# A change to a kernel

A Trainium2 kernel in raw Bass. Each change is traced through the code before it is run; then its result is given, and at the end why.

## The reference

~~~python
import numpy as np
import jax
import jax.numpy as jnp
def _softmax(x, axis=-1):
    return jax.nn.softmax(x, axis=axis)
def _gelu(x):
    return jax.nn.gelu(x, approximate=True)
def _silu(x):
    return jax.nn.silu(x)
def _sigmoid(x):
    return jax.nn.sigmoid(x)
def _layernorm(x, axis=-1, eps=1e-05):
    m = jnp.mean(x, axis=axis, keepdims=True)
    v = jnp.var(x, axis=axis, keepdims=True)
    return (x - m) / jnp.sqrt(v + eps)
def _scatter_add(tgt, idx, src, axis=0):
    return tgt.at[idx].add(src)
def _segment_sum(src, seg, n):
    return jax.ops.segment_sum(src, seg, n)
kernel_name = 'mk_adj_preln_d1_adj_r2_48ab88'
def setup_inputs(seed: int=0):
    np.random.seed(seed)
    _w = jnp.asarray
    def _rec_inputs():
        import jax
        import jax.numpy as jnp
        _gk = jax.random.key(seed)
        x = -0.0005207 + 1.001 * jax.random.normal(jax.random.fold_in(_gk, 1), (8192, 128), jnp.float32)
        _w = (1.0 + jnp.arange(8192, dtype=jnp.float32)) ** (-0.5)
        _w = _w / _w.mean()
        _pij = jnp.clip(0.00195312 * _w[:, None] * _w[None, :], 0.0, 1.0)
        _a = jax.random.uniform(jax.random.fold_in(_gk, 2), (8192, 8192)) < _pij
        adj = _a.astype(jnp.int32)
        return (x, adj)
    x, adj = _rec_inputs()
    def _L0_gnn_setup():
        import jax, jax.numpy as jnp
        import numpy as np
        ALPHA = 0.2
        NEG_INF = -9000000000000000.0
        key = jax.random.key(seed)
        k1, k2, k3, k4 = jax.random.split(key, 4)
        N, F_in, F_out = (4096, 128, 128)
        x = jax.random.normal(k1, (N, F_in), dtype=jnp.float32)
        adj = jax.random.randint(k2, (N, N), 0, 2, dtype=jnp.int32)
        W = jax.random.normal(k3, (F_in, F_out), dtype=jnp.float32) * (1.0 / np.sqrt(F_in))
        a = jax.random.normal(k4, (2 * F_out, 1), dtype=jnp.float32) * 0.05
        return {'x': x, 'adj': adj, 'W': W, 'a': a}
    _L0_gnn_all = _L0_gnn_setup()
    _L0_gnn_in = {k: v for k, v in _L0_gnn_all.items() if k in ('W', 'a')}
    del _L0_gnn_all
    return {'x': x, 'adj': adj, 'L0_gnn_W': _L0_gnn_in['W'], 'L0_gnn_a': _L0_gnn_in['a']}
def reference(x, adj, L0_gnn_W, L0_gnn_a):
    import jax
    import jax.numpy as jnp
    def _L0_gnn_ref(x, adj, W, a):
        import jax, jax.numpy as jnp
        import numpy as np
        ALPHA = 0.2
        NEG_INF = -9000000000000000.0
        h = x @ W
        F_out = h.shape[1]
        a1 = a[:F_out, 0]
        a2 = a[F_out:, 0]
        s1 = h @ a1
        s2 = h @ a2
        e = jax.nn.leaky_relu(s1[:, None] + s2[None, :], negative_slope=ALPHA)
        scores = jnp.where(adj > 0, e, NEG_INF)
        attention = jax.nn.softmax(scores, axis=1)
        h_prime = attention @ h
        return jax.nn.elu(h_prime)
    h = jnp.maximum(_layernorm(x, axis=-1), 0.0)
    x = x + _L0_gnn_ref(h, adj, L0_gnn_W, L0_gnn_a)
    return x
_drawn_inputs = setup_inputs
def setup_inputs(seed=0):
    import zlib
    import numpy as np
    out = dict(_drawn_inputs(seed))
    spreads = {}
    factors = {}
    for name, (base, spread) in spreads.items():
        noise = np.random.default_rng([zlib.crc32(name.encode()), seed]).standard_normal(out[name].shape)
        drawn = base * np.exp(spread * noise) if base else spread * noise
        out[name] = jnp.asarray(drawn.astype(out[name].dtype))
    for name, factor in factors.items():
        out[name] = (out[name] * factor).astype(out[name].dtype)
    return out
~~~

## The kernel

This version passes the check below. Parts that the changes do not touch are left out, as marked.

~~~python
import concourse.bass as bass
from concourse import mybir
from contextlib import ExitStack
dt = mybir.dt
ALU = mybir.AluOpType
ACT = mybir.ActivationFunctionType
AX = mybir.AxisListType
ALPHA = 0.2
EPS = 1e-5
TWO, SIGN = 0x40, 0x80
EDGE = TWO | SIGN
TWO4, SIGN4 = TWO * 0x01010101, SIGN * 0x01010101
FP16_TOP = 32768.0
def build(nc, x, adj, W, a, out):
    N, F = x.shape
    P = 128
    NB = N // P
    NQ = 4
    QC = N // NQ
    NH = 2
    CC = QC // NH
    NS = 4
    NT = CC // 128
    NK = 4
    NJ = NH * NT * NK
    NI = NB // 2
    CH = 2 * NH
    R = F + 1
    UW = 2 * R + 6
    CW = CC // 4
    G = NJ // NK
    XP = 4
    GP = G // XP
# ... lines 34 to 39 left out
    with ctx:
        def sb(name, shape, d):
            return ctx.enter_context(nc.sbuf_tensor(name, shape, d))
        def bank(name):
            return ctx.enter_context(nc.psum_tensor(name, [P, 512], f32))
        def sem(name):
            return ctx.enter_context(nc.semaphore(name))
# ... lines 47 to 52 left out
        s2row = sb("s2row", [P, QC], f32)
# ... lines 54 to 58 left out
        h_bound = sb("h_bound", [P, 1], f32)
        mean_h = sb("mean_h", [P, F], f32)
# ... lines 61 to 66 left out
        ident = sb("ident", [P, P], f32)
        w_sb = sb("w_sb", [P, F], f32)
# ... lines 69 to 73 left out
        small = sb("small", [P, 20], f32)
        hn_t_high = sb("hn_t_high", [P, G // 2, NK * P], f32)
        bexp = sb("bexp", [P, 2, NJ], f32)
        bscaled = sb("bscaled", [P, 2, NJ], f32)
# ... lines 78 to 95 left out
        UVR = len(uv32)
        fallback, y, ymin, yexp, positive, xres, result = [
            hn[:, i // 2, 2 * (i % 2):2 * (i % 2) + 2, :] for i in range(7)]
        early = uv_flat[:, low_start - N:low_start].bitcast(f32)
        sel = early[:, 0:NQ * P].rearrange("p (g q a) -> p g q a", g=NQ, q=NQ)
        ln = early[:, NQ * P:NQ * P + 8 * NB].rearrange("p (i b) -> p i b", b=NB)
        stats = early[:, NQ * P + 8 * NB:NQ * P + 14 * NB].rearrange("p (b i) -> p b i", i=6)
        s_turned = early[:, NQ * P + 14 * NB:NQ * P + (14 + 8 * XP) * NB].rearrange("p (j a) -> p j a", a=32)
        s1_turned, s2_turned = s_turned[:, :, 0], s_turned[:, :, 16]
        later = NQ * P + (14 + 8 * XP) * NB
        w_t, w_sq, colmean_rep, ones = [early[:, later + P * i:later + P * (i + 1)] for i in range(4)]
        sums = uv_more[:, :, :, :].rearrange("p w k f -> p (w k f)")[:, 0:2 * R]\
            .rearrange("p (i c) -> p i c", c=R)
        edge_words = [edge[:, h, :].bitcast(u32) for h in range(NH)]
        code_words = [code[:, h, :].bitcast(u32) for h in range(NH)]
        acc_plus = [bank(f"acc_plus{i}") for i in range(2)]
        acc_minus = [bank(f"acc_minus{i}") for i in range(2)]
# ... lines 113 to 116 left out
        mean_ps = acc_minus[1][:, 0:F]
        max_ps = acc_minus[1][:, F:2 * F]
        s1b_ps = acc_minus[1][:, 512 - NS * NB:512]
        HB = 4
# ... lines 121 to 126 left out
        ident_ready = sem("ident_ready")
        ones_ready = sem("ones_ready")
        weights_step = sem("weights_step")
# ... lines 130 to 144 left out
        s2row_mm = sem("s2row_mm")
        s2_copied = sem("s2_copied")
# ... lines 147 to 150 left out
        s2max_ready = sem("s2max_ready")
        bexp_ready = sem("bexp_ready")
        aexp_ready = sem("aexp_ready")
        mean_step = sem("mean_step")
        mean_mm = sem("mean_mm")
        max_mm = sem("max_mm")
        rstd_ready = sem("rstd_ready")
        s_turned_parts = sem("s_turned_parts")
        bscaled_ready = sem("bscaled_ready")
        den_high = sem("den_high")
        den_low = sem("den_low")
        h_mm = sem("h_mm")
        uv32_ready = sem("uv32_ready")
        high_ready = sem("high_ready")
        low_pool = sem("low_pool")
        low_dve = sem("low_dve")
        edge_dve = sem("edge_dve")
        signs_ready = sem("signs_ready")
        s1_fetched = sem("s1_fetched")
        code_ready = sem("code_ready")
        code_turned = sem("code_turned")
# ... lines 172 to 176 left out
        sums_ready = sem("sums_ready")
        finish_step = sem("finish_step")
        elu_exp = sem("elu_exp")
        xres_landed = sem("xres_landed")
        result_ready = sem("result_ready")
        result_stored = sem("result_stored")
        FINISH_STEPS, HALF_STEPS = 9, 8
        POOL_GROUPS = (1, 3, 5, 7, 9, 11, 13, 15)
        DVE_EVACS = (4, 8, 9, 10, 11, 12, 13, 14, 15)
        LOW_DVE = (0, 14, 15)
        block = ctx.enter_context(nc.Block())
        def parity(n, q):
            return q % 2 if isinstance(n, int) and n == 0 else q // NH
        def half(n, q):
            return q // 2 if isinstance(n, int) and n == 0 else q % NH
        def load_first(eng, q):
            for s in range(NS):
                for g in range(NQ):
                    eng.dma_start(raw_slot[q][32 * g:32 * g + 32, s, :],
                                  adj_view[g, q % 2, s // 2, s % 2, 0, :, :, CC * (q // 2):CC * (q // 2 + 1)])\
                        .then_inc(adj_landed[q], 16)
        def load_rows(eng, n, q, landed):
            for s in range(2):
                for g in (0, 2, 1, 3):
                    eng.dma_start(raw_rows[q][32 * g:32 * g + 32, s, :],
                                  adj_view[g, q // 2, q % 2, s, n, :, :, :]).then_inc(landed, 16)
        def load_xres(eng, n):
            for s in range(NS):
                eng.dma_start(xres[32 * s:32 * s + 32, :, :], x_tiles[n, s // 2, s % 2, :, :, :, :])\
                    .then_inc(xres_landed, 16)
        def store_result(eng, n):
            for s in range(NS):
                eng.dma_start(out_tiles[n, s // 2, s % 2, :, :, :, :], result[32 * s:32 * s + 32, :, :])\
                    .then_inc(result_stored, 16)
        def store_half(eng, par, parts):
            for s in parts:
                eng.dma_start(out_tiles[NI - 1, s // 2, s % 2, :, :, par, :], result[32 * s:32 * s + 32, par, :])\
                    .then_inc(result_stored, 16)
        def load_x(eng, i, quarters, landed):
            for g in quarters:
                eng.dma_start(x_sb[:, i, g, :, :], x_quarters[g, :, i, :, :])\
                    .then_inc(landed, 16)
        def by_set(gr):
            return hn_t_parts[gr // GP].rearrange("f t (k n) -> f k t n", k=NK)[:, gr % GP, :, :]\
                .rearrange("f t (g b) -> f t g b", g=NQ)
        def by_node(bank_):
            return bank_[:, :].rearrange("f (g t b) -> f t g b", g=NQ, t=NK)
        def by_quarter(row, parts):
            return row.rearrange("p (g t) -> p g t", g=NQ)[:, :, NK * XP * parts[0]:NK * XP * (parts[-1] + 1)]
        def pool_groups(gr):
            return len([g for g in POOL_GROUPS if g <= gr])
        def wait_normalised(eng, gr):
            eng.wait_ge(hn_act, gr + 1 - pool_groups(gr))
            if pool_groups(gr):
                eng.wait_ge(hn_pool, pool_groups(gr))
        def evacs_dve(gr):
            return len([g for g in DVE_EVACS if g <= gr])
        def wait_evacuated(eng, gr):
            if evacs_dve(gr):
                eng.wait_ge(evac_dve, evacs_dve(gr))
            if gr + 1 > evacs_dve(gr):
                eng.wait_ge(evac_act, gr + 1 - evacs_dve(gr))
        def lows_dve(gr):
            return len([g for g in LOW_DVE if g <= gr])
        def lows_pool(gr):
            return 2 * (gr + 1) - lows_dve(gr)
        def den_columns(h, column):
            sets = slice(NJ // NH * h, NJ // NH * (h + 1))
            return uv[:, sets, :].rearrange("p j (w c) -> p j w c", c=UW)[:, :, :, column]
        def den_values(h):
            return bexp[:, :, NJ // NH * h:NJ // NH * (h + 1)].rearrange("p w j -> p j w")
        def low_part(eng, gr, w):
            lo = uv[:, NK * gr:NK * gr + NK, UW * w + R:UW * w + R + F]
            hi = uv[:, NK * gr:NK * gr + NK, UW * w:UW * w + F]
            return eng.tensor_tensor(lo, uv32[gr % UVR][w], hi, ALU.subtract)
        @block.sync
        def _(sp):
            for g in range(NQ):
                load_x(sp, 0, (g,), x_started[g])
            sp.dma_start(w_sb[:, :], W).then_inc(w_landed, 16)
            for i in range(2):
                sp.dma_start(a_sb[:, i:i + 1], a[i * F:(i + 1) * F, :]).then_inc(w_landed, 16)
            for g in range(NQ):
                load_x(sp, 1, (g,), x_followed[g])
            for i in range(2, XP):
                load_x(sp, i, range(NQ), x_landed[i])
            for q in range(CH):
                load_first(sp, q)
            for q in range(CH):
                sp.wait_ge(edge_dve, q + 1)
                load_rows(sp, 1, q, adj_landed[q])
            sp.wait_ge(low_pool, lows_pool(G - 1))
            sp.wait_ge(low_dve, lows_dve(G - 1))
            load_xres(sp, 0)
            with sp.Fori(2, NI) as n:
                sp.wait_ge(result_ready, n - 1)
                store_result(sp, n - 2)
                load_xres(sp, n - 1)
            sp.wait_ge(result_ready, NI - 1)
            store_result(sp, NI - 2)
            load_xres(sp, NI - 1)
            sp.wait_ge(result_ready, NI)
            store_half(sp, 0, range(NS))
            sp.wait_ge(result_ready, NI + 1)
            store_half(sp, 1, (0, 1))
            sp.wait_ge(result_stored, 16 * NS * (NI + 1))
        @block.gpsimd
        def _(pool):
            pool.memset(ident[:, :], 0.0).then_inc(ident_ready, 1)
            pool.wait_ge(ident_ready, 1)
            pool.affine_select(out=ident[:, :], in_=ident[:, :], compare_op=ALU.not_equal, fill=1.0,
                               base=0, pattern=[[-1, P]], channel_multiplier=1).then_inc(ident_ready, 1)
            pool.wait_ge(ident_ready, 2)
            for g in range(NQ):
                for q in range(NQ):
                    pool.tensor_copy(sel[:, g, q, :].rearrange("p (e l) -> p e l", l=4),
                                     ident[:, 32 * g:32 * g + 32].rearrange("p (l e) -> p e l", l=4))\
                        .then_inc(ident_ready, 1)
            for gr in POOL_GROUPS:
                pool.wait_ge(rstd_ready, gr // GP + 1)
                if gr >= 4:
                    pool.wait_ge(turned, gr - 3)
                for g in range(NQ):
                    b = NQ * gr + g
                    ins = pool.tensor_scalar(hn[:, gr % 4, g, :], x_sb[:, gr // GP, g, gr % GP, :], ln[:, 7, b:b + 1],
                                             ln[:, 3, b:b + 1], ALU.mult, ALU.add)
                ins.then_inc(hn_pool, 1)
            def refill(n, q):
                pool.wait_ge(edge_dve, CH * n + q - CH + 1)
                load_rows(pool, n, q, adj_landed_pool[q])
            def den_lows(h):
                pool.wait_ge(den_high, h + 1)
                pool.tensor_tensor(den_columns(h, R + F), den_values(h), den_columns(h, F), ALU.subtract)\
                    .then_inc(den_low, 1)
            for gr in range(G):
                if gr % NT == 0:
                    den_lows(gr // NT)
                for w in range(1 if gr in LOW_DVE else 2):
                    pool.wait_ge(high_ready, 2 * gr + w + 1)
                    low_part(pool, gr, w).then_inc(low_pool, 1)
            with pool.Fori(2, NI) as n:
                for q in range(CH):
                    refill(n, q)
        @block.scalar
        def _(act):
            def signs(n, q, groups):
                c = CH * n + q
                h, slot = half(n, q), q % 2
                looped = not isinstance(n, int)
                if groups[0] == 0 and (looped or c >= 2):
                    act.wait_ge(code_turned, c - 1)
                    if looped and q % NH == 0:
                        act.wait_ge(s1_fetched, 2 * n - 3 + parity(n, q))
                for s in groups:
                    bias = s1_now[:, parity(n, q), s:s + 1] if looped else s1bias_at(n, q, s)
                    act.activation(code[:, slot, s * CC:(s + 1) * CC], s2row[:, h * CC:(h + 1) * CC],
                                   ACT.Sign, bias=bias).then_inc(signs_ready, 1)
            def fetch_s1(n, par):
                act.activation(s1_now[:, par:par + 1, :], s1bias[:, bass.ds(2 * n + par, 1), :], ACT.Copy)\
                    .then_inc(s1_fetched, 1)
            def chunk(n, q):
                signs(n, q, range(NS))
            def s1bias_at(n, q, s):
                b = 2 * n + parity(n, q)
                return s1bias[:, bass.ds(b, 1), s:s + 1].rearrange("p b s -> p (b s)")
            def scale_plus(pair, par):
                first = isinstance(pair, int) and pair == 0
                act.wait_ge(chunk_summed, CH * pair + (3 + par if first else NH * par + NH))
                act.wait_ge(pair_factors, pair + 1)
                act.activation(scaled_plus[:, par, :], acc_plus[par][:, 0:2 * R], ACT.Copy,
                               scale=a_now[:, par:par + 1]).then_inc(plus_scaled, 1)
            def fetch_factors(pair):
                act.activation(a_now[:, :], a_plus[:, bass.ds(2 * pair, 2)], ACT.Copy)\
                    .then_inc(pair_factors, 1)
            def elu_exponential(pair):
                act.wait_ge(finish_step, FINISH_STEPS * pair + 8)
                act.activation(yexp[:, :, :], ymin[:, :, :], ACT.Exp).then_inc(elu_exp, 1)
            def last_exponential(par):
                act.wait_ge(finish_step, FINISH_STEPS * (NI - 1) + HALF_STEPS * par + 7)
                act.activation(yexp[:, par, :], ymin[:, par, :], ACT.Exp).then_inc(elu_exp, 1)
            def root(i):
                part = slice(i * NB // XP, (i + 1) * NB // XP)
                act.wait_ge(var_ready, i + 1)
                act.activation(ln[:, 2, part], ln[:, 1, part], ACT.Sqrt).then_inc(root_ready, 1)
            def normalise(gr):
                act.wait_ge(rstd_ready, gr // GP + 1)
                if gr >= 4:
                    act.wait_ge(turned, gr - 3)
                for g in range(NQ):
                    b = NQ * gr + g
                    ins = act.activation(hn[:, gr % 4, g, :], x_sb[:, gr // GP, g, gr % GP, :], ACT.Identity,
                                         scale=ln[:, 7, b:b + 1], bias=ln[:, 3, b:b + 1])
                ins.then_inc(hn_act, 1)
            def evacuate(gr):
                act.wait_ge(turned, gr + 1)
                act.activation(by_set(gr), by_node(work[gr % 4]), ACT.Relu,
                               accum_out=colsum[:, gr:gr + 1]).then_inc(evac_act, 1)
            def s2_rows(i):
                act.wait_ge(s2row_mm, i + 1)
                act.activation(s2row[:, 512 * i:512 * (i + 1)].rearrange("p (m b k) -> p m b k", k=NK, b=32),
                               s2row_ps[:, :].rearrange("p (m k b) -> p m b k", k=NK, b=32),
                               ACT.Copy).then_inc(s2_copied, 1)
            def spread_wa():
                act.wait_ge(pe_weights, 3)
                act.activation(wa_rep[:, 0:32].rearrange("p (i o) -> p i o", i=2),
                               misc_ps[:, 128:130].rearrange("p (i o) -> p i o", o=1).to_broadcast([P, 2, 16]),
                               ACT.Copy).then_inc(wa_ready, 1)
                act.activation(wa_rep[:, 32:64], misc_ps[:, 129:130].to_broadcast([P, 32]), ACT.Copy)\
                    .then_inc(wa_ready, 1)
# ... lines 386 to 402 left out
            root(3)
            act.wait_ge(weights_step, 3)
            act.activation(small[:, 3:4], small[:, 2:3], ACT.Sqrt, scale=float(F)).then_inc(bound_root, 1)
            normalise(10)
            normalise(12)
            normalise(14)
            act.wait_ge(minus_one, 1)
            act.activation(small[:, 11:12], small[:, 7:8], ACT.Exp)
            s2_rows(1)
            act.wait_ge(s1bias_ready, 1)
            act.wait_ge(s2_copied, 2)
            signs(0, 0, (0, 1, 2, 3))
            def den_highs(h):
                act.wait_ge(bexp_ready, 3)
                act.activation(den_columns(h, F), den_values(h), ACT.Copy).then_inc(den_high, 1)
            def s1_columns():
                act.wait_ge(s1bias_ready, 2)
                for s in range(NS):
                    rows = slice(32 * s, 32 * s + 32)
                    ins = act.activation(s1col[rows, :], s1bias[rows, :, s], ACT.Copy)
                ins.then_inc(s1col_ready, 1)
            def row_factors():
                act.wait_ge(s1col_ready, 1)
                for i in range(2):
                    act.activation(zmax[:, i, :], s1col[:, :], ACT.Relu, scale=(2 * i - 1) * (1.0 - ALPHA),
                                   bias=small[:, 18 + i:19 + i]).then_inc(zmax_ready, 1)
                act.wait_ge(zmax_ready, 2)
                act.activation(a_plus[:, :], zmax[:, 0, :], ACT.Exp, scale=-1.0).then_inc(aexp_ready, 1)
                act.activation(a_minus[:, :], zmax[:, 1, :], ACT.Exp, scale=-1.0).then_inc(aexp_ready, 1)
            def high_parts(gr):
                for w in range(2):
                    act.wait_ge(uv32_ready, 2 * gr + w + 1)
                    act.activation(uv[:, NK * gr:NK * gr + NK, UW * w:UW * w + F],
                                   uv32[gr % UVR][w], ACT.Copy).then_inc(high_ready, 1)
            act.wait_ge(s_turned_parts, XP)
            act.wait_ge(s2_step, 2)
            act.activation(bexp[:, 0, :], s2_turned, ACT.Exp, bias=small[:, 16:17]).then_inc(bexp_ready, 1)
            act.activation(bexp[:, 1, :], s2_turned, ACT.Exp, bias=small[:, 17:18],
                           scale=ALPHA).then_inc(bexp_ready, 1)
            act.wait_ge(weights_step, 6)
            act.wait_ge(bexp_ready, 2)
            act.activation(bscaled[:, :, :], bexp[:, :, :], ACT.Copy, scale=small[:, 8:9]).then_inc(bscaled_ready, 1)
            act.wait_ge(bscaled_ready, 1)
            act.activation(bexp[:, :, :], bexp[:, :, :], ACT.Copy, scale=FP16_TOP).then_inc(bexp_ready, 1)
            den_highs(0)
            high_parts(0)
            s2_rows(2)
            signs(0, 1, (0,))
            high_parts(1)
            signs(0, 1, (1,))
            high_parts(2)
            s2_rows(3)
            signs(0, 1, (2, 3))
            high_parts(3)
            high_parts(4)
            signs(0, 2, (0,))
            high_parts(5)
            signs(0, 2, (1, 2))
            high_parts(6)
            signs(0, 2, (3,))
            high_parts(7)
            act.wait_ge(h_mm, G // 2)
# ... lines 465 to 492 left out
            def iteration(n):
                fetch_factors(n - 1)
                scale_plus(n - 1, 0)
                fetch_s1(n, 0)
                chunk(n, 0)
                chunk(n, 1)
                fetch_s1(n, 1)
                chunk(n, 2)
                scale_plus(n - 1, 1)
                chunk(n, 3)
                elu_exponential(n - 1)
# ... lines 504 to 506 left out
            fetch_factors(NI - 1)
            scale_plus(NI - 1, 0)
            last_exponential(0)
            scale_plus(NI - 1, 1)
            last_exponential(1)
            act.wait_ge(result_ready, NI + 1)
            store_half(act, 1, (2, 3))
        @block.vector
        def _(dve):
            dve.memset(ones[:, :], 1.0).then_inc(ones_ready, 1)
            dve.memset(small[:, 7:8], -1.0).then_inc(minus_one, 1)
            for i, factor in enumerate((-1.0, -ALPHA, ALPHA - 1.0, 1.0 - ALPHA)):
                dve.memset(small[:, 12 + i:13 + i], factor).then_inc(minus_one, 1)
            step = [0]
            taken = [0] * (XP + 1)
            def statistics(i, count):
                for k in range(taken[i], min(taken[i] + count, NQ * GP) if i < XP else 0):
                    g, m = k // GP, k % GP
                    if i < 2 and m == 0:
                        dve.wait_ge((x_started, x_followed)[i][g], 16)
                    elif i >= 2 and k == 0:
                        dve.wait_ge(x_landed[i], 16 * NQ)
                    dve.bn_stats(stats[:, NQ * (GP * i + m) + g, :], x_sb[:, i, g, m, :]).then_inc(stats_taken, 1)
                    taken[i] = k + 1
            def after(ins, ahead, count=1):
                step[0] += 1
                ins.then_inc(stats_step, 1)
                statistics(ahead, count)
                dve.wait_ge(stats_step, step[0])
            def variances(i):
# ... lines 537 to 548 left out
                dve.scalar_tensor_tensor(ln[:, 1, part], ln[:, 5, part], 1.0 / F, ln[:, 6, part],
                                         ALU.mult, ALU.add).then_inc(var_ready, 1)
                statistics(ahead, 3)
            def inverse_roots(i):
# ... lines 553 to 561 left out
                dve.scalar_tensor_tensor(ln[:, 3, part], ln[:, 0, part], -0.5, ln[:, 7, part],
                                         ALU.mult, ALU.mult).then_inc(rstd_ready, 1)
            def evacuate(groups):
                for gr in groups:
                    dve.wait_ge(turned, gr + 1)
                    dve.tensor_scalar(by_set(gr), by_node(work[gr % 4]), 0.0, None, ALU.max, ALU.add,
                                      accum_out=colsum[:, gr:gr + 1]).then_inc(evac_dve, 1)
            def weights():
                dve.wait_ge(w_landed, 48)
                dve.tensor_tensor(w_sq, w_sb[:, :], w_sb[:, :], ALU.mult).then_inc(weights_step, 1)
                dve.wait_ge(pe_weights, 1)
                dve.tensor_copy(w_t, misc_ps[:, 0:F]).then_inc(weights_step, 1)
            def weights_largest():
                dve.wait_ge(pe_weights, 3)
                dve.wait_ge(wa_ready, 2)
                dve.reduce_max(small[:, 2:3], misc_ps[:, 256:256 + F], AX.X).then_inc(weights_step, 1)
            def bound():
                dve.wait_ge(bound_root, 1)
                dve.tensor_scalar(h_bound[:, :], small[:, 3:4], 1e-30, None, ALU.max).then_inc(weights_step, 1)
                dve.wait_ge(weights_step, 4)
                dve.reciprocal(small[:, 6:7], h_bound[:, :]).then_inc(weights_step, 1)
                dve.wait_ge(weights_step, 5)
                dve.tensor_scalar(small[:, 8:9], small[:, 6:7], FP16_TOP, None, ALU.mult).then_inc(weights_step, 1)
            def s1_copy(parts):
                dve.wait_ge(s1_spread_mm, 2 if parts[0] else 1)
                dve.tensor_copy(by_quarter(s1bias[:, :, :].rearrange("p b s -> p (b s)"), parts),
                                by_quarter(s1b_ps, parts)).then_inc(s1bias_ready, 1)
            def s2_largest():
                dve.wait_ge(s_turned_parts, XP)
                dve.reduce_max(small[:, 0:1], s2_turned, AX.X).then_inc(s2_step, 1)
            def s2_shifts():
                dve.wait_ge(max_mm, 1)
                dve.reduce_max(small[:, 1:2], max_ps, AX.X).then_inc(s2max_ready, 1)
                dve.wait_ge(s2max_ready, 1)
                dve.wait_ge(minus_one, 5)
                dve.tensor_scalar(small[:, 16:20], small[:, 12:16], small[:, 1:2], None, ALU.mult).then_inc(s2_step, 1)
            def s_turn(i):
                dve.wait_ge(s_mm, i + 1)
                dve.transpose(s_turned[:, 16 * i:16 * (i + 1), :],
                              s_ps[i % 2][:, :].rearrange("p (j b) -> p j b", b=32))\
                    .then_inc(s_turned_parts, 1)
            def first_edges(q, parts=1, part=0):
                dve.wait_ge(adj_landed[q], 256)
                if q >= 2:
                    dve.wait_ge(code_ready, q - 1)
                columns = slice(NS * CC // parts * part, NS * CC // parts * (part + 1))
                ins = dve.tensor_scalar(edge[:, q % 2, columns],
                                        raw_slot[q].rearrange("p s c -> p (s c)")[:, columns],
                                        0.0, float(EDGE), ALU.is_gt, ALU.mult)
                if part == parts - 1:
                    ins.then_inc(edge_dve, 1)
            def edges(n, par, slots=(0, 1)):
                for s2 in slots:
                    q = 2 * par + s2
                    if isinstance(n, int) and n == 1:
                        dve.wait_ge(adj_landed[q], 384)
                    else:
                        dve.wait_ge(adj_landed_pool[q], 128 * n - 128)
                    if s2 == 0:
                        dve.wait_ge(code_ready, CH * n + 2 * par)
                    dve.tensor_scalar(edge[:, :, 2 * s2 * CC:(2 * s2 + 2) * CC].rearrange("p h (s c) -> p s h c", c=CC),
                                      raw_rows[q].rearrange("p s (h c) -> p s h c", c=CC),
                                      0.0, float(EDGE), ALU.is_gt, ALU.mult).then_inc(edge_dve, 1)
            def codes(n, q):
                c = CH * n + q
                slot = q % 2
                dve.wait_ge(edge_dve, c + 1 if isinstance(n, int) and n == 0 else CH * n + q // 2 * 2 + 2)
                dve.wait_ge(signs_ready, NS * c + NS)
                dve.scalar_tensor_tensor(code_words[slot], code_words[slot], TWO4, edge_words[slot],
                                         ALU.bitwise_xor, ALU.bitwise_and).then_inc(code_ready, 1)
            def masks(n, q, first=False):
                c = CH * n + q
                slot = q % 2
                dve.wait_ge(code_ready, c + 1)
                if not first:
                    dve.wait_ge(chunk_summed, c - 1)
                dve.transpose(plus[:, slot, :].rearrange("p (t s a) -> p s t a", s=NS, a=32),
                              code_words[slot].rearrange("p (s t b) -> p s t b", s=NS, b=32))\
                    .then_inc(code_turned, 1)
                dve.wait_ge(code_turned, c + 1)
                dve.tensor_scalar(minus[:, slot, :], plus[:, slot, :], SIGN4, 1,
                                  ALU.bitwise_and, ALU.logical_shift_right).then_inc(masks_ready, 1)
            def chunk(n, q):
                codes(n, q)
                masks(n, q)
            def add_minus(b, par):
                dve.wait_ge(plus_scaled, b + 1)
                dve.scalar_tensor_tensor(both[:, par, :], acc_minus[par][:, 0:2 * R], a_minus[:, bass.ds(b, 1)],
                                         scaled_plus[:, par, :], ALU.mult, ALU.add).then_inc(both_added, 1)
                dve.wait_ge(both_added, b + 1)
                dve.tensor_tensor(sums[:, par, :], both[:, par, 0:R], both[:, par, R:2 * R],
                                  ALU.add).then_inc(sums_ready, 1)
# ... lines 654 to 686 left out
            def finish_last(par):
# ... lines 688 to 705 left out
                dve.wait_ge(finish_step, base + 6)
                dve.tensor_scalar(ymin[:, par, :], y[:, par, :], 0.0, None, ALU.min).then_inc(finish_step, 1)
                if par == 0:
                    dve.wait_ge(xres_landed, 16 * NS * NI)
                    dve.wait_ge(result_stored, 16 * NS * (NI - 1))
                dve.scalar_tensor_tensor(positive[:, par, :], y[:, par, :], 0.0, xres[:, par, :],
                                         ALU.max, ALU.add).then_inc(finish_step, 1)
                dve.wait_ge(finish_step, base + 8)
                dve.wait_ge(elu_exp, NI + par)
                dve.scalar_tensor_tensor(result[:, par, :], yexp[:, par, :], -1.0, positive[:, par, :],
                                         ALU.add, ALU.add).then_inc(result_ready, 1)
            def column_means():
                wait_evacuated(dve, G - 1)
                dve.reduce_sum(colmean[:, :], colsum[:, :], AX.X).then_inc(mean_step, 1)
                dve.wait_ge(mean_step, 1)
                dve.tensor_scalar(colmean_rep, ones[:, :], colmean[:, :], 1.0 / N,
                                  ALU.mult, ALU.mult).then_inc(mean_step, 1)
            variances(0)
            inverse_roots(0)
# ... lines 725 to 735 left out
            evacuate((9,))
            first_edges(0, 2, 0)
            evacuate((10,))
            evacuate((11,))
            s_turn(1)
            evacuate((12,))
            evacuate((13,))
            bound()
            s1_copy((0,))
            evacuate((14,))
            evacuate((15,))
            first_edges(0, 2, 1)
            s_turn(2)
            s_turn(3)
            s2_largest()
            column_means()
            s2_shifts()
            def scaled_factors(gr):
                dve.wait_ge(h_mm, gr + 1)
                if gr >= UVR:
                    dve.wait_ge(low_pool, lows_pool(gr - UVR))
                    dve.wait_ge(low_dve, lows_dve(gr - UVR))
                h4 = work[gr % HB][:, :].rearrange("p (k f) -> p k f", k=NK)
                for w in range(2):
                    factor = bscaled[:, w, NK * gr:NK * gr + NK].rearrange("p (k o) -> p k o", o=1)\
                        .to_broadcast([P, NK, F])
                    dve.tensor_tensor(uv32[gr % UVR][w], h4, factor, ALU.mult).then_inc(uv32_ready, 1)
            def low(gr):
                dve.wait_ge(high_ready, 2 * gr + 2)
                low_part(dve, gr, 1).then_inc(low_dve, 1)
            dve.wait_ge(bscaled_ready, 1)
            scaled_factors(0)
            codes(0, 0)
            masks(0, 0, first=True)
            s1_copy((1, 2, 3))
            low(0)
            scaled_factors(1)
            scaled_factors(2)
            first_edges(1)
            scaled_factors(3)
            dve.wait_ge(mean_mm, 1)
            dve.tensor_copy(mean_h[:, :], mean_ps).then_inc(mean_step, 1)
            codes(0, 1)
            scaled_factors(4)
            masks(0, 1, first=True)
            scaled_factors(5)
            scaled_factors(6)
            first_edges(2)
            scaled_factors(7)
            scaled_factors(8)
            codes(0, 2)
            scaled_factors(9)
            masks(0, 2)
            first_edges(3)
            scaled_factors(10)
            scaled_factors(11)
            scaled_factors(12)
            codes(0, 3)
            scaled_factors(13)
            masks(0, 3)
            scaled_factors(14)
            scaled_factors(15)
            low(14)
            edges(1, 0, (0,))
# ... lines 800 to 826 left out
        def _(pe):
            pe.wait_ge(w_landed, 48)
            pe.wait_ge(ident_ready, 2)
            pe.transpose(misc_ps[:, 0:F], w_sb[:, :], ident[:, :]).then_inc(pe_weights, 1)
            pe.wait_ge(weights_step, 2)
            pe.matmul(misc_ps[:, 256:256 + F], ones[:, :], w_sq, start=True, stop=True)\
                .then_inc(pe_weights, 1)
            pe.matmul(misc_ps[:, 128:130], w_t, a_sb[:, :], start=True, stop=True).then_inc(pe_weights, 1)
            def sets_of(i):
                part = hn_t_low if i < 2 else hn_t_high[:, :, :]
                sets = part.rearrange("f m (k g b) -> f g (m k) b", k=NK, g=NQ)
                return sets[:, :, NK * GP * (i % 2):NK * GP * (i % 2 + 1), :]
            def s_along(i):
                wait_evacuated(pe, GP * i + GP - 1)
                pe.wait_ge(wa_ready, 2)
                if i >= 2:
                    pe.wait_ge(s_turned_parts, i - 1)
                for g in range(NQ):
                    ins = pe.matmul(s_ps[i % 2][32 * g:32 * g + 32, :], wa_rep[:, 0:32], sets_of(i)[:, g, :, :],
                                    start=True, stop=True)
                ins.then_inc(s_mm, 1)
            def s2row_along(i):
                if i:
                    pe.wait_ge(s2_copied, i)
                for g in range(NQ):
                    ins = pe.matmul(s2row_ps[32 * g:32 * g + 32, :], wa_rep[:, 32:64], sets_of(i)[:, g, :, :],
                                    start=True, stop=True)
                ins.then_inc(s2row_mm, 1)
            def s1_spread(parts):
                pe.wait_ge(s_turned_parts, parts[-1] + 1)
                if parts[0]:
                    pe.wait_ge(s2max_ready, 1)
                pe.wait_ge(ident_ready, 2 + NQ * NQ)
                turned_parts = s1_turned[:, 4 * NS * parts[0]:4 * NS * (parts[-1] + 1)]
                for g in range(NQ):
                    ins = pe.matmul(by_quarter(s1b_ps, parts)[:, g, :], sel[:, g, :, :].rearrange("p q a -> p (q a)"),
                                    turned_parts.rearrange("p (t s r) -> p t r s", s=NS, r=2), start=True, stop=True)
                ins.then_inc(s1_spread_mm, 1)
            def largest_spread():
                pe.wait_ge(s2_step, 1)
                pe.wait_ge(s1bias_ready, 1)
                pe.matmul(max_ps, small[:, 0:1].to_broadcast([P, P]), ident[:, :], start=True, stop=True)\
                    .then_inc(max_mm, 1)
            def h_group(gr):
                if gr >= HB:
                    pe.wait_ge(uv32_ready, 2 * (gr - HB) + 2)
                for k in range(NK):
                    ins = pe.matmul(work[gr % HB][:, P * k:P * (k + 1)], hn_t[gr][:, P * k:P * (k + 1)],
                                    w_sb[:, :], start=True, stop=True)
                ins.then_inc(h_mm, 1)
            for gr in range(G):
# ... lines 878 to 890 left out
                if gr == 13:
                    pe.wait_ge(weights_step, 3)
                    s1_spread((0,))
            s_along(2)
            s_along(3)
            h_group(0)
            largest_spread()
            h_group(1)
            s2row_along(2)
            s1_spread((1, 2, 3))
            h_group(2)
            h_group(3)
            plus8 = [plus[:, i, :].bitcast(dt.float8e4).rearrange("p (t i k) -> p t k i", t=NT, k=NK)
                     for i in range(2)]
            minus8 = [minus[:, i, :].bitcast(dt.float8e4).rearrange("p (t i k) -> p t k i", t=NT, k=NK)
                      for i in range(2)]
            def products(par, slot, gr):
                for k in range(NK):
                    j = NK * gr + k
                    ends = dict(start=(j == 0), stop=(j == NJ - 1))
                    pe.matmul(acc_plus[par][:, 0:2 * R], plus8[slot][:, gr % NT, k, :], uv[:, j, 0:2 * R], **ends)
                    ins = pe.matmul(acc_minus[par][:, 0:2 * R], minus8[slot][:, gr % NT, k, :],
                                    uv[:, j, UW:UW + 2 * R], **ends)
                return ins
            def chunk(n, q):
                pe.wait_ge(masks_ready, CH * n + q + 1)
                pe.ldweights(uv[:, 0, 0:P], tile_position=(0, 0))
                for t in range(NT):
                    ins = products(q // NH, q % 2, NT * (q % NH) + t)
                ins.then_inc(chunk_summed, 1)
            BEHIND = 4
            def first_products(par, gr):
                pe.wait_ge(low_pool, lows_pool(gr))
                pe.wait_ge(low_dve, lows_dve(gr))
                if gr % NT == 0:
                    pe.wait_ge(den_low, gr // NT + 1)
                    pe.wait_ge(masks_ready, 2 * (gr // NT) + par + 1)
                ins = products(par, par, gr)
                if gr % NT == NT - 1:
                    ins.then_inc(chunk_summed, 1)
            def first_half(gr):
                h_group(gr + HB)
                first_products(0, gr)
            first_half(0)
            pe.wait_ge(mean_step, 2)
            pe.wait_ge(s1bias_ready, 2)
            pe.matmul(mean_ps, colmean_rep, w_sb[:, :], start=True, stop=True).then_inc(mean_mm, 1)
            first_half(1)
            s2row_along(3)
            for gr in range(2, BEHIND):
                first_half(gr)
            pe.wait_ge(mean_step, 3)
            pe.wait_ge(s2_copied, XP)
            for gr in range(BEHIND, NT):
                first_half(gr)
# ... lines 946 to 954 left out
            with pe.Fori(1, NI) as n:
                for q in range(CH):
                    if q % NH == 0:
                        pe.wait_ge(both_added, 2 * n + q // NH - 1)
                    chunk(n, q)
_INS = ['x', 'adj', 'L0_gnn_W', 'L0_gnn_a']
def kernel(**inputs):
# ... lines 962 to 966 left out
    for name in _INS:
        arr = _np.ascontiguousarray(inputs[name])
        arrays[f"in_{name}_dram"] = arr
        args.append(nc.dram_tensor(f"in_{name}_dram", arr.shape, mybir.dt.from_np(arr.dtype),
                                   kind="ExternalInput").ap())
    args.append(nc.dram_tensor("out_dram", tuple(inputs['x'].shape), dt.float32, kind="ExternalOutput").ap())
# ... lines 973 to 976 left out
~~~

## The check

Each version is built for the chip and then run in the instruction-level simulator with its race detector on. The run must end, and the outputs must be finite and agree with the reference within bounds. A version can fail by a data race, a semaphore race, a deadlock, NaN or inf, wrong values, a read of memory that it has not written, or a refusal by the build. The simulator fills memory that was never written with NaN and refuses most reads of bytes that still belong to an earlier tile.

## Change 1, to the kernel above

~~~diff
--- before.py
+++ after.py
@@ -103,7 +103,7 @@
         s_turned = early[:, NQ * P + 14 * NB:NQ * P + (14 + 8 * XP) * NB].rearrange("p (j a) -> p j a", a=32)
         s1_turned, s2_turned = s_turned[:, :, 0], s_turned[:, :, 16]
         later = NQ * P + (14 + 8 * XP) * NB
-        w_t, w_sq, colmean_rep, ones = [early[:, later + P * i:later + P * (i + 1)] for i in range(4)]
+        w_t, w_sq, colmean_rep, ones, minus_ident = [early[:, later + P * i:later + P * (i + 1)] for i in range(5)]
         sums = uv_more[:, :, :, :].rearrange("p w k f -> p (w k f)")[:, 0:2 * R]\
             .rearrange("p (i c) -> p i c", c=R)
         edge_words = [edge[:, h, :].bitcast(u32) for h in range(NH)]
@@ -156,7 +156,8 @@
         max_mm = sem("max_mm")
         rstd_ready = sem("rstd_ready")
         s_turned_parts = sem("s_turned_parts")
-        bscaled_ready = sem("bscaled_ready")
+        w_bounded = sem("w_bounded")
+        den_scaled = sem("den_scaled")
         den_high = sem("den_high")
         den_low = sem("den_low")
         h_mm = sem("h_mm")
@@ -180,10 +181,11 @@
         xres_landed = sem("xres_landed")
         result_ready = sem("result_ready")
         result_stored = sem("result_stored")
+        result_stored_pool = sem("result_stored_pool")
         FINISH_STEPS, HALF_STEPS = 9, 8
         POOL_GROUPS = (1, 3, 5, 7, 9, 11, 13, 15)
         DVE_EVACS = (4, 8, 9, 10, 11, 12, 13, 14, 15)
-        LOW_DVE = (0, 14, 15)
+        LOW_DVE = (0, 1, 2, 8, 11, 14, 15)
         block = ctx.enter_context(nc.Block())
         def parity(n, q):
             return q % 2 if isinstance(n, int) and n == 0 else q // NH
@@ -208,10 +210,10 @@
             for s in range(NS):
                 eng.dma_start(out_tiles[n, s // 2, s % 2, :, :, :, :], result[32 * s:32 * s + 32, :, :])\
                     .then_inc(result_stored, 16)
-        def store_half(eng, par, parts):
+        def store_half(eng, par, parts, stored):
             for s in parts:
                 eng.dma_start(out_tiles[NI - 1, s // 2, s % 2, :, :, par, :], result[32 * s:32 * s + 32, par, :])\
-                    .then_inc(result_stored, 16)
+                    .then_inc(stored, 16)
         def load_x(eng, i, quarters, landed):
             for g in quarters:
                 eng.dma_start(x_sb[:, i, g, :, :], x_quarters[g, :, i, :, :])\
@@ -244,7 +246,7 @@
             sets = slice(NJ // NH * h, NJ // NH * (h + 1))
             return uv[:, sets, :].rearrange("p j (w c) -> p j w c", c=UW)[:, :, :, column]
         def den_values(h):
-            return bexp[:, :, NJ // NH * h:NJ // NH * (h + 1)].rearrange("p w j -> p j w")
+            return bscaled[:, :, NJ // NH * h:NJ // NH * (h + 1)].rearrange("p w j -> p j w")
         def low_part(eng, gr, w):
             lo = uv[:, NK * gr:NK * gr + NK, UW * w + R:UW * w + R + F]
             hi = uv[:, NK * gr:NK * gr + NK, UW * w:UW * w + F]
@@ -276,10 +278,11 @@
             store_result(sp, NI - 2)
             load_xres(sp, NI - 1)
             sp.wait_ge(result_ready, NI)
-            store_half(sp, 0, range(NS))
+            store_half(sp, 0, range(NS), result_stored)
             sp.wait_ge(result_ready, NI + 1)
-            store_half(sp, 1, (0, 1))
-            sp.wait_ge(result_stored, 16 * NS * (NI + 1))
+            store_half(sp, 1, (0, 1), result_stored)
+            sp.wait_ge(result_stored, 16 * NS * (NI + 1) - 16)
+            sp.wait_ge(result_stored_pool, 16)
         @block.gpsimd
         def _(pool):
             pool.memset(ident[:, :], 0.0).then_inc(ident_ready, 1)
@@ -292,6 +295,7 @@
                     pool.tensor_copy(sel[:, g, q, :].rearrange("p (e l) -> p e l", l=4),
                                      ident[:, 32 * g:32 * g + 32].rearrange("p (l e) -> p e l", l=4))\
                         .then_inc(ident_ready, 1)
+            pool.tensor_scalar(minus_ident, ident[:, :], -1.0, None, ALU.mult).then_inc(ident_ready, 1)
             for gr in POOL_GROUPS:
                 pool.wait_ge(rstd_ready, gr // GP + 1)
                 if gr >= 4:
@@ -301,6 +305,8 @@
                     ins = pool.tensor_scalar(hn[:, gr % 4, g, :], x_sb[:, gr // GP, g, gr % GP, :], ln[:, 7, b:b + 1],
                                              ln[:, 3, b:b + 1], ALU.mult, ALU.add)
                 ins.then_inc(hn_pool, 1)
+            pool.wait_ge(weights_step, 6)
+            pool.tensor_scalar(w_sb[:, :], w_sb[:, :], small[:, 8:9], None, ALU.mult).then_inc(w_bounded, 1)
             def refill(n, q):
                 pool.wait_ge(edge_dve, CH * n + q - CH + 1)
                 load_rows(pool, n, q, adj_landed_pool[q])
@@ -317,6 +323,8 @@
             with pool.Fori(2, NI) as n:
                 for q in range(CH):
                     refill(n, q)
+            pool.wait_ge(result_ready, NI + 1)
+            store_half(pool, 1, (3,), result_stored_pool)
         @block.scalar
         def _(act):
             def signs(n, q, groups):
@@ -413,7 +421,7 @@
             act.wait_ge(s2_copied, 2)
             signs(0, 0, (0, 1, 2, 3))
             def den_highs(h):
-                act.wait_ge(bexp_ready, 3)
+                act.wait_ge(den_scaled, 1)
                 act.activation(den_columns(h, F), den_values(h), ACT.Copy).then_inc(den_high, 1)
             def s1_columns():
                 act.wait_ge(s1bias_ready, 2)
@@ -435,15 +443,13 @@
                     act.activation(uv[:, NK * gr:NK * gr + NK, UW * w:UW * w + F],
                                    uv32[gr % UVR][w], ACT.Copy).then_inc(high_ready, 1)
             act.wait_ge(s_turned_parts, XP)
+            act.wait_ge(s2max_ready, 1)
+            act.activation(bexp[:, 0, :], s2_turned, ACT.Exp, bias=small[:, 1:2]).then_inc(bexp_ready, 1)
             act.wait_ge(s2_step, 2)
-            act.activation(bexp[:, 0, :], s2_turned, ACT.Exp, bias=small[:, 16:17]).then_inc(bexp_ready, 1)
             act.activation(bexp[:, 1, :], s2_turned, ACT.Exp, bias=small[:, 17:18],
                            scale=ALPHA).then_inc(bexp_ready, 1)
-            act.wait_ge(weights_step, 6)
             act.wait_ge(bexp_ready, 2)
-            act.activation(bscaled[:, :, :], bexp[:, :, :], ACT.Copy, scale=small[:, 8:9]).then_inc(bscaled_ready, 1)
-            act.wait_ge(bscaled_ready, 1)
-            act.activation(bexp[:, :, :], bexp[:, :, :], ACT.Copy, scale=FP16_TOP).then_inc(bexp_ready, 1)
+            act.activation(bscaled[:, :, :], bexp[:, :, :], ACT.Copy, scale=FP16_TOP).then_inc(den_scaled, 1)
             den_highs(0)
             high_parts(0)
             s2_rows(2)
@@ -451,10 +457,11 @@
             high_parts(1)
             signs(0, 1, (1,))
             high_parts(2)
+            signs(0, 1, (2, 3))
             s2_rows(3)
-            signs(0, 1, (2, 3))
             high_parts(3)
             high_parts(4)
+            act.wait_ge(s2_copied, XP)
             signs(0, 2, (0,))
             high_parts(5)
             signs(0, 2, (1, 2))
@@ -510,12 +517,12 @@
             scale_plus(NI - 1, 1)
             last_exponential(1)
             act.wait_ge(result_ready, NI + 1)
-            store_half(act, 1, (2, 3))
+            store_half(act, 1, (2,), result_stored)
         @block.vector
         def _(dve):
             dve.memset(ones[:, :], 1.0).then_inc(ones_ready, 1)
             dve.memset(small[:, 7:8], -1.0).then_inc(minus_one, 1)
-            for i, factor in enumerate((-1.0, -ALPHA, ALPHA - 1.0, 1.0 - ALPHA)):
+            for i, factor in enumerate((1.0, ALPHA, 1.0 - ALPHA, ALPHA - 1.0)):
                 dve.memset(small[:, 12 + i:13 + i], factor).then_inc(minus_one, 1)
             step = [0]
             taken = [0] * (XP + 1)
@@ -591,7 +598,7 @@
                 dve.reduce_max(small[:, 0:1], s2_turned, AX.X).then_inc(s2_step, 1)
             def s2_shifts():
                 dve.wait_ge(max_mm, 1)
-                dve.reduce_max(small[:, 1:2], max_ps, AX.X).then_inc(s2max_ready, 1)
+                dve.tensor_reduce(small[:, 1:2], max_ps, AX.X, ALU.min).then_inc(s2max_ready, 1)
                 dve.wait_ge(s2max_ready, 1)
                 dve.wait_ge(minus_one, 5)
                 dve.tensor_scalar(small[:, 16:20], small[:, 12:16], small[:, 1:2], None, ALU.mult).then_inc(s2_step, 1)
@@ -739,17 +746,17 @@
             evacuate((11,))
             s_turn(1)
             evacuate((12,))
-            evacuate((13,))
             bound()
             s1_copy((0,))
+            evacuate((13,))
             evacuate((14,))
             evacuate((15,))
-            first_edges(0, 2, 1)
             s_turn(2)
             s_turn(3)
             s2_largest()
             column_means()
             s2_shifts()
+            first_edges(0, 2, 1)
             def scaled_factors(gr):
                 dve.wait_ge(h_mm, gr + 1)
                 if gr >= UVR:
@@ -757,24 +764,27 @@
                     dve.wait_ge(low_dve, lows_dve(gr - UVR))
                 h4 = work[gr % HB][:, :].rearrange("p (k f) -> p k f", k=NK)
                 for w in range(2):
-                    factor = bscaled[:, w, NK * gr:NK * gr + NK].rearrange("p (k o) -> p k o", o=1)\
+                    factor = bexp[:, w, NK * gr:NK * gr + NK].rearrange("p (k o) -> p k o", o=1)\
                         .to_broadcast([P, NK, F])
                     dve.tensor_tensor(uv32[gr % UVR][w], h4, factor, ALU.mult).then_inc(uv32_ready, 1)
             def low(gr):
                 dve.wait_ge(high_ready, 2 * gr + 2)
                 low_part(dve, gr, 1).then_inc(low_dve, 1)
-            dve.wait_ge(bscaled_ready, 1)
+            dve.wait_ge(w_bounded, 1)
+            dve.wait_ge(bexp_ready, 2)
             scaled_factors(0)
             codes(0, 0)
+            scaled_factors(1)
             masks(0, 0, first=True)
+            low(0)
             s1_copy((1, 2, 3))
-            low(0)
-            scaled_factors(1)
             scaled_factors(2)
+            low(1)
             first_edges(1)
             scaled_factors(3)
+            low(2)
             dve.wait_ge(mean_mm, 1)
-            dve.tensor_copy(mean_h[:, :], mean_ps).then_inc(mean_step, 1)
+            dve.tensor_scalar(mean_h[:, :], mean_ps, h_bound[:, :], 1.0 / FP16_TOP, ALU.mult, ALU.mult).then_inc(mean_step, 1)
             codes(0, 1)
             scaled_factors(4)
             masks(0, 1, first=True)
@@ -785,11 +795,13 @@
             scaled_factors(8)
             codes(0, 2)
             scaled_factors(9)
+            low(8)
             masks(0, 2)
             first_edges(3)
             scaled_factors(10)
             scaled_factors(11)
             scaled_factors(12)
+            low(11)
             codes(0, 3)
             scaled_factors(13)
             masks(0, 3)
@@ -865,9 +877,12 @@
             def largest_spread():
                 pe.wait_ge(s2_step, 1)
                 pe.wait_ge(s1bias_ready, 1)
-                pe.matmul(max_ps, small[:, 0:1].to_broadcast([P, P]), ident[:, :], start=True, stop=True)\
+                pe.wait_ge(ident_ready, 3 + NQ * NQ)
+                pe.matmul(max_ps, small[:, 0:1].to_broadcast([P, P]), minus_ident, start=True, stop=True)\
                     .then_inc(max_mm, 1)
             def h_group(gr):
+                if gr == 0:
+                    pe.wait_ge(w_bounded, 1)
                 if gr >= HB:
                     pe.wait_ge(uv32_ready, 2 * (gr - HB) + 2)
                 for k in range(NK):
@@ -900,6 +915,7 @@
             s1_spread((1, 2, 3))
             h_group(2)
             h_group(3)
+            s2row_along(3)
             plus8 = [plus[:, i, :].bitcast(dt.float8e4).rearrange("p (t i k) -> p t k i", t=NT, k=NK)
                      for i in range(2)]
             minus8 = [minus[:, i, :].bitcast(dt.float8e4).rearrange("p (t i k) -> p t k i", t=NT, k=NK)
@@ -933,10 +949,10 @@
                 first_products(0, gr)
             first_half(0)
             pe.wait_ge(mean_step, 2)
+            pe.wait_ge(w_bounded, 1)
             pe.wait_ge(s1bias_ready, 2)
             pe.matmul(mean_ps, colmean_rep, w_sb[:, :], start=True, stop=True).then_inc(mean_mm, 1)
             first_half(1)
-            s2row_along(3)
             for gr in range(2, BEHIND):
                 first_half(gr)
             pe.wait_ge(mean_step, 3)
~~~

### Trace

**Step 1. The hunks in order.**
- `early` is cut into five views instead of four; `minus_ident` is new.
- `bscaled_ready` goes; `w_bounded`, `den_scaled` and `result_stored_pool` come. `LOW_DVE` grows from 3 groups to 7.
- `store_half` takes a semaphore. `den_values` reads `bscaled`.
- SP's final waits are split, and Pool stores part 3 of the last half.
- Pool writes `minus_ident` and scales `w_sb` in place.
- ACT: `den_highs` waits on `den_scaled`, the first exponent uses `small[:, 1:2]`, `bscaled` is now `bexp * FP16_TOP`, `s2_rows(3)` moves behind the signs, and a wait on `s2_copied` is added.
- DVE: signs of the factors flip, the maximum becomes a minimum, `evacuate((13,))`, `first_edges(0, 2, 1)`, `low` and `scaled_factors` move, and `mean_h` is rescaled.
- PE: `largest_spread` uses `minus_ident`, `h_group(0)` and the mean wait on `w_bounded`, and `s2row_along(3)` moves earlier.

**Step 2. Does the fifth view fit?** N=8192, P=F=128, NB=64, XP=4. `early` is 8192 elements of `uv_flat` cast to f32; if these are 2 bytes wide, as the `FP16_TOP` scaling suggests, it has 4096 words. `later` = 512+46·64 = 3456, and 3456+5·128 = 4096, so it ends exactly at `low_start`. The earlier views end at 3968, so none overlaps.

**Step 3. Who writes and reads `minus_ident`?** Pool's `ident_ready` counts 1, 2, sixteen `sel` copies to 18, then 19. PE waits `3 + NQ * NQ` = 19. The older wait for 18 could be met early only if the new instruction completed before a `sel` copy. The Trainium skill's GPSIMD page says each core starts instruction N+1 after finishing its share of N, and completion needs all cores, so N cannot complete later. Pool reads `ident` after `wait_ge(ident_ready, 2)`. Overwriting through `uv` starts with `den_highs(0)`, which follows `den_scaled`, `bexp_ready` 2, `s2_step` 2 and thus `max_mm`. Closed.

**Step 4. The sign algebra.** `max_ps[m,n]` = -small0[n]; the minimum is -max. Factors (1, α, 1-α, α-1) times -max equal the old (-1, -α, α-1, 1-α) times max. So `small[:, 16:20]` is unchanged, and `small[:, 1:2]` equals the old bias in column 16. ACT reads it after `s2max_ready` 1. The minimum reads one PSUM tensor, which is legal on VectorE. The positional order of `tensor_reduce` matches `reduce_max`'s out, in, axis followed by the operation; the printed lines show nothing against it.

**Step 5. Scaling `w_sb` in place.** The other printed readers of the unscaled bytes are `w_sq` (`weights_step` 1) and the PE transpose, which `pe_weights` 1 puts before `weights_step` 2. Pool waits 6, reached by the last line of `bound()`, which also writes `small[:, 8:9]`. Both later matmuls wait on `w_bounded`. Numerically: h carries 32768/`h_bound`, multiplied by `bexp`; formerly `bscaled` carried that factor. The denominator is still `bexp`·32768. `mean_h` becomes `mean_ps`·`h_bound`/32768, the unscaled mean. `h_bound` was written on DVE itself and `weights_step` 4 was waited there. Bounds for fp16 are as before.

**Step 6. `bexp` and `bscaled`.** ACT no longer rewrites `bexp`, and DVE waits `bexp_ready` 2 before reading it. `bscaled` is written before `den_scaled` 1; ACT waits that, and Pool's `den_lows` follows `den_high`, so it is ordered too. No printed line still waits for `bexp_ready` 3 or `bscaled_ready`; the left-out ACT lines cannot be judged.

**Step 7. Can the new waits form a cycle near the start?** `bound()` and `s1_copy((0,))` now precede `evacuate((13,))`. `s1_copy` needs `s1_spread((0,))` at PE's `gr == 13`, which needs `weights_step` 3 and one turned part. Transposing group 13 into `work[1]` needs group 9 evacuated, already done. Part of this loop is left out. `bound_root` comes before ACT's `normalise(10)`. Pool reaches its `w_sb` line after group 15, which waits `turned` 12. PE then leaves `h_group(0)`. `first_edges(0, 2, 1)` still precedes `codes(0, 0)`, and no printed line in between waits on `edge_dve`.

**Step 8. `s2row_along(3)` earlier.** It waits `s2_copied` 3, met by `s2_rows(2)` after `high_parts(0)`. That needs only `uv32_ready` 2, from `h_group(0)`, and `s2row_mm` 3; both come earlier on PE. DVE's `low(0)` needs `high_ready` 2 and its `s1_copy((1, 2, 3))` needs the earlier spread. The only printed non-PE reader of the `s2row_ps` bank here is `s2_rows`, and `s2_copied` orders it. `signs(0, 1)` reads columns 0:1024, covered by copies 0 and 1; `signs(0, 2)` reads 1024:2048 after the new wait for 4. Closed.

**Step 9. The low parts.** Pool does one part for the seven groups, and `lows_pool(gr)` = 2(gr+1) - `lows_dve(gr)`: lows_pool(0)=1, lows_pool(2)=3, lows_pool(8)=13, lows_pool(15)=25. Pool's loop gives the same. DVE issues 0, 1, 2, 8, 11, 14 in increasing order; 15 is left out, as before. For UVR of 2, `scaled_factors(3)` needs low 1, `(4)` low 2, `(10)` low 8, `(13)` low 11: all are issued before. A larger UVR is looser.

`low(1)` and `low(2)` need `high_parts(1)` and `(2)`, which follow `scaled_factors(1)` and `(2)`. `low(8)` waits `high_ready` 18, after ACT's `h_mm` 8, which PE reaches in `first_half(3)`, needing lows 0 to 2 and `mean_mm`'s inputs. `signs(0, 3)` needs `code_turned` 2, already given by `masks(0, 1)`. `low(11)` follows `masks(0, 2)`; `h_group(12)` is issued before `first_products(0, 8)`. No printed cycle; lines 465 to 492 are left out.

**Step 10. Does `low(8)` write live bytes of `early` or `hn_t_low`?** It follows the high parts of its sets, which wait for `h_mm` 8, so PE's reads through `h_group(7)`, the spreads and the mean are complete. Closed.

**Step 11. The stores.** `result_stored` gets 31·4 + 4 + 2 + 1 = 131 DMAs; SP waits 16·132 - 16 = 16·131. Pool's one DMA gives 16 on its own semaphore, waited too. `result_ready` ends at 31 + 2 = 33 = NI+1, the value Pool waits. The earlier wait of 16·NS·(NI-1) precedes all halves.

**Step 12. Weighing.** No fault is found on the printed lines. The riskiest new access is the in-place scaling of `w_sb`, closed by `pool.wait_ge(weights_step, 6)` before it and `pe.wait_ge(w_bounded, 1)` after. What remains is hidden ACT order around `low(8)` and `low(11)`. The forecast is that the version passes.

Verdict before the run: it passes the check (chance of passing: 84 in 100).

### Result

The version passed the check. It also gave the right result on a Trainium2 chip.

## Why change 1 passed

A near version failed with a data race:

~~~text
RaceCondition: Single-core race (core 0)
READ(s2row) without proper synchronization with prior op WRITE(s2row) which is Activation instruction #69, but this READ is only synchronized with Activation instructions through #68.
Prior Instruction I-671 : ACT Activation wait:S[s2row_mm]>=4 out=[dt.float32@s2row_set+1536:[[2048, 128], [1, 512]]] in=[dt.float32@acc_plus1_set:[[512, 128], [128, 4], [1, 32], [32, 4]], 0, 1, 0] func=ActivationFunctionType.Copy  update:S[s2_copied]++1
[cut]
~~~

From that version to this one:

~~~diff
--- before.py
+++ after.py
@@ -462,4 +462,5 @@
             high_parts(3)
             high_parts(4)
+            act.wait_ge(s2_copied, XP)
             signs(0, 2, (0,))
             high_parts(5)
~~~

The most fragile place is on ACT. `s2_rows(3)` writes `s2row` columns 1536 to 2047, and `signs(0, 2, (0,))` reads 1024 to 2047 on the same engine. Program order between two activations on ACT does not satisfy the race detector; that rule comes from the message. The line that closes it is `act.wait_ge(s2_copied, XP)`, with XP = 4.

The near version differs only by lacking that line. Its message names the write to `s2row_set+1536` by the instruction that waits `s2row_mm` at 4, which is `s2_rows(3)`, Activation #69. The reader is synchronized only through #68, likely the last instruction of `signs(0, 1, (2, 3))`. The message as printed does not name the reader, which is likely `signs(0, 2, (0,))`.

In the passing kernel before the change, `s2_rows(3)` stood ahead of `signs(0, 1, (2, 3))`. DVE's `codes(0, 1)` waits `signs_ready` 8 and precedes `scaled_factors(4)`, whose `uv32_ready` 10 `high_parts(4)` awaits. That chain proved the copy complete. Moving the copy behind those signs leaves it just outside the chain, and the wait on `code_turned` 1 in `signs` cannot cover it. What the near version does on the chip was not run; this version gave the right result there.

The trace in hindsight. The pass was reached for a sound reason: Step 8 decided it, assigning columns 1024:2048 to `signs(0, 2)`, "covered by copies 0 and 1; `signs(0, 2)` reads 1024:2048 after the new wait for 4". Step 12 ranked the `w_sb` scaling as riskiest, while the near run shows that the `s2row` read is what breaks when one line is missing.

Step 9 has one false number: "lows_pool(8)=13". LOW_DVE holds 0, 1, 2 and 8 up to group 8, so the value is 18 - 4 = 14.

Steps 9 and 10 lean on left-out ACT lines for the high parts from group 8 on. The run settles that no deadlock or reported race comes from them in the simulator, and that `minus_ident` raises none there.

To carry over. When a copy is moved past instructions on the same engine, check whether the semaphore chain that reaches its reader ran through those instructions; if it did, the reader needs another wait that covers the copy, such as one on the copy's own semaphore, or an explicit drain, unless another chain still proves the copy complete.
